# A change to a kernel

A Trainium2 kernel in Tile for eight cores. Each change is traced through the code before it is run; then its result is given, and at the end why.

## The inputs

From the reference program:

~~~python
kernel_name = 'mk_adaln_ffn_d2_seqx_r4_6b55d6'
~~~

The reference program's inputs, by name, type and shape, before any split over the cores:

~~~text
x: bfloat16 [16, 256, 512]
cond_2048: bfloat16 [16, 512]
L0_cond_rms_weight: bfloat16 [512]
L0_cond_Wk: bfloat16 [512, 512]
L0_cond_Wo: bfloat16 [512, 512]
L0_cond_ln_gamma: bfloat16 [512]
L0_cond_ln_beta: bfloat16 [512]
L0_ffn_w1: bfloat16 [2048, 512]
L0_ffn_w2: bfloat16 [2048, 512]
L0_ffn_w3: bfloat16 [512, 2048]
L1_ffn_Wr: bfloat16 [512, 8]
L1_ffn_We: bfloat16 [8, 512, 512]
L1_ffn_be: bfloat16 [8, 512]
~~~

## The kernel

This version passes the check below.

~~~python
from concourse import mybir
from concourse.masks import make_identity
F32 = mybir.dt.float32
BF16 = mybir.dt.bfloat16
F16 = mybir.dt.float16
U32 = mybir.dt.uint32
ALU = mybir.AluOpType
AF = mybir.ActivationFunctionType
AX = mybir.AxisListType
PE, DVE, ACT, POOL = mybir.EngineType.PE, mybir.EngineType.DVE, mybir.EngineType.Activation, mybir.EngineType.Pool
EIGHT = ("core_a", "core_b", "hbm")
GROUPS = [list(range(8))]
MAGIC = 1536.0
def input_shard_spec():
    return {
        "x": (EIGHT, None, None),
        "L0_ffn_w1": (EIGHT, None),
        "L0_ffn_w2": (EIGHT, None),
        "L0_ffn_w3": (None, EIGHT),
    }
def kernel(tc, ins, outs):
    nc = tc.nc
    x_d, cond_d = ins["x"], ins["cond_2048"]
    out_d = outs[0]
    V, S, G, T = nc.vector, nc.scalar, nc.gpsimd, nc.tensor
    with (
        tc.sbuf_pool(name="const", bufs=1) as cp,
        tc.sbuf_pool(name="work", bufs=2) as wp,
        tc.sbuf_pool(name="dual", bufs=2) as dp,
        tc.sbuf_pool(name="small", bufs=4) as sp,
        tc.psum_pool(name="pmm", bufs=4) as pmm,
        tc.psum_pool(name="ptr", bufs=2) as ptr,
        tc.psum_pool(name="pacc", bufs=2) as pacc,
    ):
        region = tc.manual_schedule(engines={PE, DVE, ACT, POOL})
        region.__enter__()
        st_cm = tc.sbuf_pool(name="start", bufs=1)
        stp = st_cm.__enter__()
        x_sb = cp.tile([128, 4, 512], BF16, name="x_sb")
        w12n = [stp.tile([128, 2, 512], BF16, name=f"w{k}n") for k in (1, 2)]
        w3n = stp.tile([128, 4, 256], BF16, name="w3n")
        wkn = stp.tile([128, 4, 512], BF16, name="wkn")
        won = stp.tile([128, 4, 512], BF16, name="won")
        condn = stp.tile([16, 512], BF16, name="condn")
        rmsn = stp.tile([4, 128], BF16, name="rmsn")
        gam = cp.tile([128, 512], BF16, name="gam")
        bet = cp.tile([128, 512], BF16, name="bet")
        wr = cp.tile([128, 4, 8], BF16, name="wr")
        be = cp.tile([8, 512], BF16, name="be")
        nc.sync.dma_start(out=x_sb[:], in_=x_d[:, :, :].rearrange("b (p t) c -> p b (t c)", t=2))
        nc.scalar.dma_start(out=condn[:], in_=cond_d[:, :])
        nc.scalar.dma_start(out=w12n[0][:], in_=ins["L0_ffn_w1"][:, :].rearrange("(j p) c -> p j c", p=128))
        nc.sync.dma_start(out=wkn[:], in_=ins["L0_cond_Wk"][:, :].rearrange("(a p) c -> p a c", p=128))
        nc.scalar.dma_start(out=w12n[1][:], in_=ins["L0_ffn_w2"][:, :].rearrange("(j p) c -> p j c", p=128))
        nc.sync.dma_start(out=rmsn[:], in_=ins["L0_cond_rms_weight"][:].rearrange("(a p) -> a p", p=128))
        nc.sync.dma_start(out=w3n[:], in_=ins["L0_ffn_w3"][:, :].rearrange("(a p) c -> p a c", p=128))
        nc.sync.dma_start(out=won[:], in_=ins["L0_cond_Wo"][:, :].rearrange("(a p) c -> p a c", p=128))
        nc.sync.dma_start(out=gam[:], in_=ins["L0_cond_ln_gamma"][:].partition_broadcast(128))
        nc.sync.dma_start(out=bet[:], in_=ins["L0_cond_ln_beta"][:].partition_broadcast(128))
        nc.sync.dma_start(out=wr[:], in_=ins["L1_ffn_Wr"][:, :].rearrange("(a p) e -> p a e", p=128))
        nc.sync.dma_start(out=be[:], in_=ins["L1_ffn_be"][:, :])
        sq = cp.tile([128, 512], BF16, name="sq")
        zb = stp.tile([128, 512], BF16, name="zb")
        V.memset(zb[:], 0.0)
        idb = cp.tile([128, 128], BF16, name="idb")
        make_identity(nc, idb[:])
        idh = cp.tile([128, 128], F16, name="idh")
        V.tensor_copy(idh[:], idb[:])
        id16 = cp.tile([16, 16], F32, name="id16")
        V.tensor_copy(id16[:], idb[0:16, 0:16])
        onesf = cp.tile([128, 128], F32, name="onesf")
        V.memset(onesf[:], 1.0)
        indf = cp.tile([128, 8], F32, name="indf")
        V.tensor_reduce(out=indf[:], in_=idb[:].rearrange("p (n k) -> p n k", k=16), axis=AX.X, op=ALU.add)
        ind = cp.tile([128, 8], BF16, name="ind")
        V.tensor_copy(ind[:], indf[:])
        mask2 = cp.tile([128, 64], BF16, name="mask2")
        V.tensor_tensor(out=mask2[:], in0=idb[:, 0:64], in1=idb[:, 64:128], op=ALU.add)
        iota8 = cp.tile([128, 8], F32, name="iota8")
        G.iota(iota8[:], pattern=[[1, 8]], base=0, channel_multiplier=0, allow_small_or_imprecise_dtypes=True)
        mhalf = cp.tile([128, 1], F32, name="mhalf")
        V.memset(mhalf[:], -0.5)
        coef = cp.tile([128, 8, 18], BF16, name="coef")
        V.memset(coef[:], 0.0)
        X = [cp.tile([128, 8, 136], BF16, name=f"X{b}") for b in range(2)]
        for b in range(2):
            V.memset(X[b][:, :, 0:8], 0.0)
        part = cp.tile([128, 3], F32, name="part")
        allpart = cp.tile([128, 8, 3], F32, name="allpart")
        w12 = [cp.tile([128, 8, 512], BF16, name=f"w12_{q}") for q in range(4)]
        w3 = [cp.tile([128, 8, 512], BF16, name=f"w3_{j}") for j in range(2)]
        sjs = [dp.tile([128, 2, 2, 4, 64], BF16, name="two") for j in range(2)]
        s12 = [sjs[q // 2][:, q % 2] for q in range(4)]
        s3 = [cp.tile([128, 512], BF16, name=f"s3_{j}") for j in range(2)]
        mw = cp.tile([128, 3], F32, name="mw")
        sw = cp.tile([128, 3], F32, name="sw")
        wq = [stp.tile([128, 2, 512], F16, name=f"wq{k}") for k in range(2)]
        w3q = stp.tile([128, 4, 256], F16, name="w3q")
        wkT = stp.tile([128, 4, 512], BF16, name="wkT")
        woT = stp.tile([128, 4, 512], BF16, name="woT")
        condT = cp.tile([128, 4, 16], F32, name="condT")
        qv = cp.tile([128, 4], F32, name="qv")
        W = cp.tile([128, 8, 18, 64], BF16, name="W")
        def bcast(cc, i, dst, src):
            cc.remote_dma_broadcast_einops(dst, src, remote_sem=cc.sems[i], repeat="R p c -> S p R c")
        def transpose_half(src, dst, hp, copy):
            pt = ptr.tile([128, 8, 128], BF16, name="tr")
            for h2 in range(2):
                for a in range(4):
                    T.transpose(pt[:, h2 * 4 + a], src[:, a, (2 * hp + h2) * 128:(2 * hp + h2 + 1) * 128], idb[:])
            copy(dst[:, 2 * hp:2 * hp + 2].rearrange("p a c -> p (a c)"), pt[:].rearrange("p a c -> p (a c)"))
        def rstd_pow(out, in_):
            G.tensor_tensor(out=out, in0=in_, in1=mhalf[0:out.shape[0], :], op=ALU.pow)
        def conv_weights(g, eng=G):
            eng.tensor_tensor(out=W[:, g], in0=mask2[:].unsqueeze(1).to_broadcast([128, 18, 64]),
                            in1=coef[:, g].unsqueeze(2).to_broadcast([128, 18, 64]), op=ALU.mult)
        cc_cm = tc.collective(replica_groups=GROUPS, shared_outs=[allpart[:], *[w[:] for w in w12], *[w[:] for w in w3]], sems=7)
        cc = cc_cm.__enter__()
        warm = pmm.tile([128, 512], F32, name="mm")
        def keep_warm(n):
            for _ in range(n):
                T.matmul(warm[:], lhsT=zb[:, 0:128], rhs=zb[:], start=True, stop=True)
        keep_warm(8)
        pbr = pacc.tile([128, 4, 16], F32, name="acc")
        for a in range(4):
            for b in range(2):
                for tt in range(2):
                    T.matmul(pbr[:, a, 8 * b:8 * b + 8], lhsT=x_sb[:, 2 * b + tt, a * 128:(a + 1) * 128], rhs=ind[:], start=(tt == 0), stop=(tt == 1))
        brf = stp.tile([128, 4, 16], F32, name="brf")
        V.tensor_copy(brf[:], pbr[:])
        br = stp.tile([128, 2, 4, 16], BF16, name="br")
        V.tensor_copy(br[:, 0], brf[:])
        V.tensor_tensor(out=br[:, 1], in0=brf[:], in1=br[:, 0], op=ALU.subtract)
        keep_warm(1)
        pcs = pacc.tile([128, 1024], BF16, name="acc")
        for a in range(4):
            T.transpose(pcs[:, a * 16:(a + 1) * 16], condn[:, a * 128:(a + 1) * 128], idb[0:16, 0:16])
        condn2 = woT[0:16, 2:4].rearrange("p a c -> p (a c)").rearrange("p (g s c) -> p g s c", g=8, s=2)
        for s in range(2):
            V.tensor_copy(condn2[:, :, s], condn[:].rearrange("p (g c) -> p g c", c=64))
        for g in range(8):
            T.transpose(pcs[:, 128 + 16 * g:144 + 16 * g], condn2[:, g].rearrange("p s c -> p (s c)"), idb[0:16, 0:16])
        V.tensor_copy(condT[:].rearrange("p a k -> p (a k)"), pcs[:, 0:64])
        taps = pcs[:, 128:256].rearrange("p (g k) -> p g k", k=16)
        V.tensor_copy(coef[0:64, :, 2:18], taps[0:64])
        V.tensor_copy(coef[64:128, :, 1:17], taps[64:128])
        conv_weights(0)
        conv_weights(1)
        S.activation(woT[:, 2 * 0:2 * 0 + 2], w12n[0][:], AF.Abs, accum_out=part[:, 0:1])
        transpose_half(wkn, wkT, 0, V.tensor_copy)
        transpose_half(wkn, wkT, 1, V.tensor_copy)
        S.activation(woT[:, 0:2], w12n[1][:], AF.Abs, accum_out=part[:, 1:2])
        V.tensor_reduce(out=part[:, 2:3], in_=w3n[:], axis=AX.XY, op=ALU.add, apply_absolute_value=True)
        bcast(cc, 0, allpart[:], part[:])
        pr = pacc.tile([128, 4], BF16, name="acc")
        T.transpose(pr[:], rmsn[:], idb[0:4, 0:4])
        keep_warm(3)
        V.tensor_tensor(out=qv[:], in0=pr[:], in1=condT[:, :, 1], op=ALU.mult)
        def project(wT):
            pk = pacc.tile([128, 4, 16], F32, name="acc")
            for kt in range(4):
                for i in range(2):
                    for a in range(4):
                        T.matmul(pk[:, kt], lhsT=wT[:, a, kt * 128:(kt + 1) * 128], rhs=br[:, i, a], start=(a + i == 0), stop=(a == 3 and i == 1))
            return pk
        pk = project(wkT)
        kqs = stp.tile([128, 2, 4, 16], F32, name="kqs")
        S.activation(kqs[:, 1], pk[:], AF.Square)
        V.tensor_tensor(out=kqs[:, 0], in0=pk[:], in1=qv[:].unsqueeze(2).to_broadcast([128, 4, 16]), op=ALU.mult)
        keep_warm(2)
        psc = pacc.tile([16, 2], F32, name="acc")
        for i in (1, 0):
            for kt in range(4):
                T.matmul(psc[:, i:i + 1], lhsT=kqs[:, i, kt], rhs=onesf[:, 0:1], start=(kt == 0), stop=(kt == 3))
        v16 = stp.tile([16, 3], F32, name="v16")
        V.tensor_scalar(out=v16[:, 0:1], in0=psc[:, 1:2], scalar1=1.0 / 512, scalar2=1e-6, op0=ALU.mult, op1=ALU.add)
        rstd_pow(v16[:, 1:2], v16[:, 0:1])
        V.tensor_tensor(out=v16[:, 2:3], in0=psc[:, 0:1], in1=v16[:, 1:2], op=ALU.mult)
        transpose_half(won, woT, 0, S.copy)
        transpose_half(won, woT, 1, V.tensor_copy)
        psb = pacc.tile([128, 16], F32, name="acc")
        T.matmul(psb[:], lhsT=v16[:, 2:3].to_broadcast([16, 128]), rhs=id16[:], start=True, stop=True)
        mx = stp.tile([128, 2], F32, name="mx")
        pb2 = psb[:].rearrange("p (b n) -> p b n", b=2)
        V.tensor_reduce(out=mx[:], in_=pb2, axis=AX.X, op=ALU.max)
        sc = stp.tile([128, 2, 8], F32, name="sc")
        V.tensor_tensor(out=sc[:], in0=pb2, in1=mx[:].unsqueeze(2).to_broadcast([128, 2, 8]), op=ALU.subtract)
        S.activation(sc[:], sc[:], AF.Exp)
        cc.wait_inc(cc.sems[0], 16, acquire=[allpart[:]])
        pm = pacc.tile([128, 24], F32, name="acc")
        T.matmul(pm[:], lhsT=onesf[:], rhs=allpart[:].rearrange("p r c -> p (r c)"), start=True, stop=True)
        V.tensor_reduce(out=mw[:], in_=pm[:].rearrange("p (r c) -> p c r", c=3), axis=AX.X, op=ALU.add)
        V.tensor_scalar(out=mw[:], in0=mw[:], scalar1=1.0 / (2048 * 512), scalar2=1e-5, op0=ALU.mult, op1=ALU.max)
        V.reciprocal(out=sw[:], in_=mw[:])
        def quant_w(dst, src, m):
            S.activation(dst, src, AF.Copy, scale=m, bias=MAGIC)
        def clip_w(dst):
            V.tensor_scalar(out=dst, in0=dst, scalar1=MAGIC - 1, scalar2=MAGIC + 1, op0=ALU.max, op1=ALU.min)
        for k in range(2):
            quant_w(wq[k][:, 0], w12n[k][:, 0], sw[:, k:k + 1])
        conv_weights(2)
        pP = project(woT)
        ssum = stp.tile([128, 2], F32, name="ssum")
        V.tensor_reduce(out=ssum[:], in_=sc[:], axis=AX.X, op=ALU.add)
        V.reciprocal(out=ssum[:], in_=ssum[:])
        at4 = stp.tile([128, 4, 16], F32, name="at4")
        V.tensor_tensor(out=at4[:], in0=pP[:], in1=sc[:].rearrange("p b n -> p (b n)").unsqueeze(1).to_broadcast([128, 4, 16]), op=ALU.mult)
        prf = stp.tile([128, 4, 2], F32, name="prf")
        V.tensor_reduce(out=prf[:], in_=at4[:].rearrange("p a (b n) -> p a b n", b=2), axis=AX.X, op=ALU.add)
        V.tensor_tensor(out=prf[:], in0=prf[:], in1=ssum[:].unsqueeze(1).to_broadcast([128, 4, 2]), op=ALU.mult)
        prh = stp.tile([128, 2, 4, 2], BF16, name="prh")
        V.tensor_copy(prh[:, 0], prf[:])
        V.tensor_tensor(out=prh[:, 1], in0=prf[:], in1=prh[:, 0], op=ALU.subtract)
        pproj = []
        def proj(b):
            pp = pacc.tile([128, 512], F32, name="acc")
            for a in range(4):
                for i in range(2):
                    T.matmul(pp[:, a * 128:(a + 1) * 128], lhsT=prh[:, i, a, b:b + 1].to_broadcast([128, 128]), rhs=idb[:], start=(i == 0), stop=(i == 1))
            pproj.append(pp)
        def trans12(j):
            for k in range(2):
                pt = ptr.tile([128, 8, 128], F16, name="tr")
                for it in range(4):
                    T.transpose(pt[:, it], wq[k][:, j, it * 128:(it + 1) * 128], idh[:])
                for u in range(2):
                    S.activation(s12[2 * j + u][:, k], pt[:, 0:4, u * 64:(u + 1) * 64], AF.Copy, bias=-MAGIC)
        def bcast12(j):
            for u in range(2):
                q = 2 * j + u
                bcast(cc, 1 + q, w12[q][:], s12[q].rearrange("p a b c -> p (a b c)"))
                cc.wait_inc(cc.sems[1 + q], 16, acquire=[w12[q][:]])
        w3_ready = {}
        def send3(j):
            pt = ptr.tile([128, 8, 128], F16, name="tr")
            for a in range(4):
                T.transpose(pt[:, a], w3q[:, a, j * 128:(j + 1) * 128], idh[:])
            w3_ready[j] = S.activation(s3[j][:], pt[:, 0:4].rearrange("p a b -> p (a b)"), AF.Copy, bias=-MAGIC)
            bcast(cc, 5 + j, w3[j][:], s3[j][:])
            cc.wait_inc(cc.sems[5 + j], 16, acquire=[w3[j][:]])
        def quant_v(ss, d, name):
            v = sp.tile([128, 1], F32, name=f"{name}_v")
            V.tensor_scalar(out=v[:], in0=ss, scalar1=1.0 / d, scalar2=1e-6, op0=ALU.mult, op1=ALU.add)
            r = sp.tile([128, 1], F32, name=f"{name}_r")
            rstd_pow(r[:], v[:])
            return r
        def quant_m(r, mxv, name):
            dq = sp.tile([128, 1], F32, name=f"{name}_dq")
            V.tensor_scalar(out=dq[:], in0=mxv, scalar1=r[:], scalar2=1e-5, op0=ALU.mult, op1=ALU.max)
            V.tensor_scalar(out=dq[:], in0=dq[:], scalar1=1.0 / 127, scalar2=None, op0=ALU.mult)
            qm = sp.tile([128, 1], F32, name=f"{name}_qm")
            V.reciprocal(out=qm[:], in_=dq[:])
            V.tensor_tensor(out=qm[:], in0=qm[:], in1=r[:], op=ALU.mult)
            return qm, dq
        xqT, dq_x, qxs = {}, {}, {}
        def norm(t, late):
            z = wp.tile([128, 512], F32, name="z", bufs=4)
            (G if late else V).tensor_tensor(out=z[:], in0=x_sb[:, t], in1=pproj[t // 2][:], op=ALU.add)
            yield
            st = sp.tile([128, 6], F32, name="st")
            V.bn_stats(out=st[:], in_=z[:])
            mv = sp.tile([128, 2], F32, name="mv")
            V.bn_aggr(out=mv[:], in_=st[:])
            ve = sp.tile([128, 1], F32, name="ve")
            V.tensor_scalar(out=ve[:], in0=mv[:, 1:2], scalar1=1e-6, scalar2=None, op0=ALU.add)
            rs = sp.tile([128, 1], F32, name="rs")
            rstd_pow(rs[:], ve[:])
            yield
            if late:
                nb = sp.tile([128, 1], F32, name="nb")
                V.tensor_scalar(out=nb[:], in0=mv[:, 0:1], scalar1=rs[:], scalar2=-1.0, op0=ALU.mult, op1=ALU.mult)
                S.activation(z[:], z[:], AF.Identity, scale=rs[:], bias=nb[:])
                G.tensor_tensor(out=z[:], in0=z[:], in1=gam[:], op=ALU.mult)
                G.tensor_tensor(out=z[:], in0=z[:], in1=bet[:], op=ALU.add)
            else:
                V.scalar_tensor_tensor(out=z[:], in0=z[:], scalar=mv[:, 0:1], in1=gam[:], op0=ALU.subtract, op1=ALU.mult)
                yield
                V.scalar_tensor_tensor(out=z[:], in0=z[:], scalar=rs[:], in1=bet[:], op0=ALU.mult, op1=ALU.add)
            mz = sp.tile([128, 1], F32, name="mz")
            V.tensor_reduce(out=mz[:], in_=z[:], axis=AX.X, op=ALU.max, apply_absolute_value=True)
            ss = sp.tile([128, 1], F32, name="ssx")
            S.activation(sq[:], z[:], AF.Square, accum_out=ss[:])
            r = quant_v(ss[:], 512, "qx")
            yield
            qm, dq = quant_m(r, mz[:], "qx")
            qx = wp.tile([128, 512], F16, name="qx")
            if late:
                S.activation(qx[:], z[:], AF.Copy, scale=qm[:], bias=MAGIC)
            else:
                V.tensor_scalar(out=qx[:], in0=z[:], scalar1=qm[:], scalar2=MAGIC, op0=ALU.mult, op1=ALU.add)
            qxs[t] = qx
            dd = cp.tile([128, 2], F32, name=f"dd{t}")
            V.tensor_tensor(out=dd[:], in0=dq[:].to_broadcast([128, 2]), in1=mw[:, 0:2], op=ALU.mult)
            dq_x[t] = dd
            yield
        npt = {}
        def norm_t(t, part=None):
            if part in (None, 0):
                npt[t] = ptr.tile([128, 8, 128], F16, name="tr")
                for a in range(4):
                    T.transpose(npt[t][:, a], qxs[t][:, a * 128:(a + 1) * 128], idh[:])
            if part in (None, 1):
                xqT[t] = cp.tile([128, 4, 128], BF16, name=f"xqT{t}")
                V.tensor_scalar(out=xqT[t][:], in0=npt[t][:, 0:4], scalar1=MAGIC + 127, scalar2=-MAGIC, op0=ALU.min, op1=ALU.add)
        hs, mxs, sss, hT = {}, {}, {}, {}
        def up_init(t):
            hs[t] = wp.tile([128, 2, 2, 512], BF16, name="h")
            mxs[t] = sp.tile([128, 4], F32, name="mxc")
            sss[t] = sp.tile([128, 4], F32, name="ssc")
        ups = {}
        def up(t, q, post=True):
            j, u = q // 2, q % 2
            h = hs[t]
            wv = w12[q][:].rearrange("p r (w i v) -> p r w i v", w=2, i=4)
            pa = pmm.tile([128, 512], F32, name="mm")
            for a in range(4):
                T.matmul(pa[:], lhsT=xqT[t][:, a], rhs=wv[:, :, 0, a], start=(a == 0), stop=(a == 3))
            pb = pmm.tile([128, 512], F32, name="mm")
            for a in range(4):
                T.matmul(pb[:], lhsT=xqT[t][:, a], rhs=wv[:, :, 1, a], start=(a == 0), stop=(a == 3))
            ups[t, q] = pa, pb
            if post:
                up_post(t, q)
        def up_post(t, q):
            j, u = q // 2, q % 2
            h = hs[t]
            pa, pb = ups.pop((t, q))
            sl = wp.tile([128, 512], F32, name="z", bufs=4)
            S.activation(sl[:], pa[:], AF.Silu, scale=dq_x[t][:, 0:1])
            V.scalar_tensor_tensor(out=h[:, j, u], in0=pb[:], scalar=dq_x[t][:, 1:2], in1=sl[:], op0=ALU.mult, op1=ALU.mult)
            V.tensor_reduce(out=mxs[t][:, q:q + 1], in_=h[:, j, u], axis=AX.X, op=ALU.max, apply_absolute_value=True)
            S.activation(sq[:, 0:512], h[:, j, u], AF.Square, accum_out=sss[t][:, q:q + 1])
        n0, n1, n2, n3 = (norm(t, t > 1) for t in range(4))
        clip_w(wq[0][:, 0])
        clip_w(wq[1][:, 0])
        proj(0)
        trans12(0)
        proj(1)
        keep_warm(6)
        bcast12(0)
        next(n0)
        pjs = cp.tile([128, 512], F32, name="pjs")
        S.copy(pjs[:], pproj[1][:])
        for k in range(2):
            quant_w(wq[k][:, 1], w12n[k][:, 1], sw[:, k:k + 1])
        next(n0)
        next(n0)
        next(n0)
        clip_w(wq[0][:, 1])
        clip_w(wq[1][:, 1])
        trans12(1)
        keep_warm(3)
        pp1, pproj[1] = pproj[1], pjs
        next(n2)
        next(n0)
        norm_t(0, 0)
        keep_warm(2)
        next(n1)
        norm_t(0, 1)
        bcast12(1)
        quant_w(w3q[:, 0:2], w3n[:, 0:2], sw[:, 2:3])
        quant_w(w3q[:, 2:4], w3n[:, 2:4], sw[:, 2:3])
        next(n1)
        next(n3)
        next(n1)
        clip_w(w3q[:])
        next(n1)
        up_init(0)
        up(0, 0, False)
        send3(0)
        send3(1)
        next(n2)
        next(n1)
        region.__exit__(None, None, None)
        region = tc.manual_schedule(engines={PE, POOL})
        region.__enter__()
        up_post(0, 0)
        cc_cm.__exit__(None, None, None)
        st_cm.__exit__(None, None, None)
        we_cm = tc.sbuf_pool(name="experts", bufs=1)
        wep = we_cm.__enter__()
        we = [wep.tile([128, 4, 512], BF16, name=f"we{e}") for e in range(8)]
        for e in range(8):
            ld = nc.sync.dma_start(out=we[e][:], in_=ins["L1_ffn_We"][e].rearrange("(a p) f -> p a f", p=128))
            tc.add_manual_dep(ld.ins, w3_ready[1].ins.name, mybir.DependencyInfo(mybir.DependencyClass.Sync, mybir.DependencyReason.DATA), reason="expert loads follow the weight exchange")
        x1 = cp.tile([128, 4, 512], BF16, name="x1")
        og = [cp.tile([128, 8, 512], BF16, name=f"og{t}") for t in range(4)]
        dys = {}
        def quant_h(t):
            ss = sp.tile([128, 1], F32, name="ssh")
            V.tensor_reduce(out=ss[:], in_=sss[t][:], axis=AX.X, op=ALU.add)
            mh = sp.tile([128, 1], F32, name="mh")
            V.tensor_reduce(out=mh[:], in_=mxs[t][:], axis=AX.X, op=ALU.max)
            qm, dq = quant_m(quant_v(ss[:], 2048, "qh"), mh[:], "qh")
            dys[t] = sp.tile([128, 1], F32, name="dy")
            V.tensor_tensor(out=dys[t][:], in0=dq[:], in1=mw[:, 2:3], op=ALU.mult)
            qh = wp.tile([128, 2, 8, 2, 64], F16, name="qh")
            for j in range(2):
                V.tensor_scalar(out=qh[:, j].rearrange("p r u v -> p u r v"), in0=hs[t][:, j].rearrange("p u (r v) -> p u r v", r=8),
                                scalar1=qm[:], scalar2=MAGIC, op0=ALU.mult, op1=ALU.add)
            return qh
        hTs = {}
        def down_t(t, qh):
            hT = hTs[t] = wp.tile([128, 2, 8, 128], BF16, name="hT")
            for j in range(2):
                pt = ptr.tile([128, 8, 128], F16, name="tr")
                for r in range(8):
                    T.transpose(pt[:, r], qh[:, j, r].rearrange("p u v -> p (u v)"), idh[:])
                V.tensor_scalar(out=hT[:, j], in0=pt[:], scalar1=MAGIC + 127, scalar2=-MAGIC, op0=ALU.min, op1=ALU.add)
        def down_m(t):
            hT = hTs[t]
            py = pacc.tile([128, 512], F32, name="acc")
            for j in range(2):
                for r in range(8):
                    T.matmul(py[:], lhsT=hT[:, j, r], rhs=w3[j][:, r], start=(j + r == 0), stop=(j == 1 and r == 7))
            V.scalar_tensor_tensor(out=x1[:, t], in0=py[:], scalar=dys[t][:], in1=x_sb[:, t], op0=ALU.mult, op1=ALU.add)
        pX = {}
        def to_phase(t):
            b, tt = t // 2, t % 2
            if tt == 0:
                pX[b] = ptr.tile([128, 8, 128], BF16, name="tr")
            for g in range(8):
                T.transpose(pX[b][64 * tt:64 * tt + 64, g], x1[:, t, g * 64:(g + 1) * 64], idb[:])
            S.copy(X[b][64 * tt:64 * tt + 64, :, 8:136], pX[b][64 * tt:64 * tt + 64])
        def conv(b):
            xc = dp.tile([128, 4, 2, 128], BF16, name="two")
            for half in range(2):
                pc = pmm.tile([128, 4, 128], F32, name="mm")
                for gg in range(4):
                    g = 4 * half + gg
                    for d in range(9):
                        T.matmul(pc[:, gg], lhsT=W[:, g, 16 - 2 * d:18 - 2 * d].rearrange("p s c -> p (s c)"),
                                 rhs=X[b][:, g, 8 - d:136 - d], start=(d == 0), stop=(d == 8))
                pv = pc[:].rearrange("p (a g) c -> p a g c", g=2)
                for s in range(2):
                    for g2 in range(2):
                        o = xc[64 * g2:64 * g2 + 64, 2 * half:2 * half + 2, s]
                        i = pv[64 * (1 - s):64 * (1 - s) + 64, :, g2]
                        if (g2 + s) % 2 == 0:
                            S.copy(o, i)
                        else:
                            V.tensor_copy(o, i)
            return xc
        pls = {}
        def router(t, xc):
            b = t // 2
            if t % 2 == 0:
                pls[b] = pacc.tile([128, 2, 8], F32, name="acc")
            pl = pls[b][:, t % 2]
            for a in range(4):
                T.matmul(pl, lhsT=xc[:, a, t % 2], rhs=wr[:, a], start=(a == 0), stop=(a == 3))
            lg = sp.tile([128, 8], F32, name="lg")
            V.tensor_copy(lg[:], pl)
            v8 = sp.tile([128, 8], F32, name="v8")
            V.max(out=v8[:], in_=lg[:])
            i8 = sp.tile([128, 8], U32, name="i8")
            V.max_index(out=i8[:], in_max=v8[:], in_values=lg[:])
            gi = sp.tile([128, 4], F32, name="gi")
            V.tensor_copy(gi[:, 0:2], i8[:, 0:2])
            dl = sp.tile([128, 1], F32, name="dl")
            V.tensor_tensor(out=dl[:], in0=v8[:, 0:1], in1=v8[:, 1:2], op=ALU.subtract)
            th = sp.tile([128, 1], F32, name="th")
            S.activation(th[:], dl[:], AF.Tanh, scale=0.5)
            V.tensor_scalar(out=gi[:, 2:3], in0=th[:], scalar1=0.5, scalar2=0.5, op0=ALU.mult, op1=ALU.add)
            V.tensor_scalar(out=gi[:, 3:4], in0=th[:], scalar1=-0.5, scalar2=0.5, op0=ALU.mult, op1=ALU.add)
            g1 = sp.tile([128, 8], F32, name="g1")
            V.tensor_scalar(out=g1[:], in0=iota8[:], scalar1=gi[:, 0:1], scalar2=gi[:, 2:3], op0=ALU.is_equal, op1=ALU.mult)
            gt = cp.tile([128, 8], F32, name=f"gt{t}")
            V.tensor_scalar(out=gt[:], in0=iota8[:], scalar1=gi[:, 1:2], scalar2=gi[:, 3:4], op0=ALU.is_equal, op1=ALU.mult)
            V.tensor_tensor(out=gt[:], in0=gt[:], in1=g1[:], op=ALU.add)
            gb = sp.tile([128, 8], BF16, name="gb")
            V.tensor_copy(gb[:], gt[:])
            return gt, gb
        def gate_t(t, gb):
            pg = ptr.tile([8, 128], BF16, name="tr")
            T.transpose(pg[:], gb[:], idb[:])
            gT = cp.tile([8, 128], BF16, name=f"gT{t}")
            V.tensor_copy(gT[:], pg[:])
            return gT
        accs, outs_t = {}, {}
        def moe(t, xc, gt, experts, gb=None, c=slice(0, 512)):
            n = c.stop - c.start
            if t not in accs:
                accs[t] = wp.tile([128, 512], F32, name="macc")
                outs_t[t] = wp.tile([128, 512], BF16, name="o")
            acc, o = accs[t], outs_t[t]
            for e in experts:
                pe = pmm.tile([128, n], F32, name="mm")
                for a in range(4):
                    T.matmul(pe[:], lhsT=xc[:, a, t % 2], rhs=we[e][:, a, c], start=(a == 0), stop=(a == 3))
                V.scalar_tensor_tensor(out=(o[:, c] if e == 7 else acc[:, c]), in0=pe[:], scalar=gt[:, e:e + 1],
                                       in1=(x1[:, t, c] if e == 0 else acc[:, c]), op0=ALU.mult, op1=ALU.add)
                if e == 2 and gb is not None:
                    gTs[t] = gate_t(t, gb)
                if e == 6:
                    pbe = pacc.tile([128, n], F32, name="acc")
                    T.matmul(pbe[:], lhsT=gTs[t][:], rhs=be[:, c], start=True, stop=True)
                    V.tensor_tensor(out=acc[:, c], in0=pbe[:], in1=acc[:, c], op=ALU.add)
        gTs = {}
        def store(co, i, t, c=slice(0, 512)):
            b, tt = t // 2, t % 2
            co.wait_inc(co.sems[i], 16, acquire=[og[t][:, :, c]])
            nc.sync.dma_start(out=out_d[:, :, c].rearrange("(r b) (p q) c -> b q p r c", b=2, q=2)[b, tt], in_=og[t][:, :, c])
        with tc.collective(replica_groups=GROUPS, shared_outs=[g[:] for g in og], sems=5, stream="out") as co:
            up_init(1)
            up(0, 1)
            norm_t(1)
            next(n2)
            up(1, 0)
            next(n3)
            next(n2)
            next(n3)
            next(n3)
            up(1, 1)
            up(0, 2)
            up(1, 2)
            norm_t(2)
            up(0, 3)
            q0 = quant_h(0)
            up(1, 3)
            q1 = quant_h(1)
            for g in range(3, 8):
                conv_weights(g)
            up_init(2)
            up(2, 0)
            norm_t(3)
            up(2, 1)
            down_t(0, q0)
            up(2, 2)
            down_m(0)
            down_t(1, q1)
            up(2, 3)
            q2 = quant_h(2)
            down_m(1)
            up_init(3)
            up(3, 0)
            to_phase(0)
            to_phase(1)
            up(3, 1)
            down_t(2, q2)
            xc0 = conv(0)
            down_m(2)
            gt0, gb0 = router(0, xc0)
            gt1, gb1 = router(1, xc0)
            up(3, 2)
            to_phase(2)
            up(3, 3)
            q3 = quant_h(3)
            moe(0, xc0, gt0, range(0, 5), gb0)
            down_t(3, q3)
            moe(0, xc0, gt0, range(5, 7))
            down_m(3)
            moe(0, xc0, gt0, range(7, 8))
            bcast(co, 0, og[0][:], outs_t[0][:])
            to_phase(3)
            moe(1, xc0, gt1, range(0, 2))
            xc1 = conv(1)
            moe(1, xc0, gt1, range(2, 4), gb1)
            gt2, gb2 = router(2, xc1)
            gt3, gb3 = router(3, xc1)
            moe(1, xc0, gt1, range(4, 8))
            bcast(co, 1, og[1][:], outs_t[1][:])
            moe(2, xc1, gt2, range(8), gb2)
            bcast(co, 2, og[2][:], outs_t[2][:])
            lo, hi = slice(0, 256), slice(256, 512)
            moe(3, xc1, gt3, range(8), gb3, lo)
            bcast(co, 3, og[3][:, :, lo], outs_t[3][:, lo])
            moe(3, xc1, gt3, range(8), None, hi)
            bcast(co, 4, og[3][:, :, hi], outs_t[3][:, hi])
            for t in range(3):
                store(co, t, t)
            store(co, 3, 3, lo)
            store(co, 4, 3, hi)
        we_cm.__exit__(None, None, None)
        region.__exit__(None, None, None)
~~~

## The check

Each version is built for the chip and then run in the instruction-level simulator with its race detector on. The run must end, and the outputs must be finite and agree with the reference within bounds. A version can fail by a data race, a semaphore race, a deadlock, NaN or inf, wrong values, a read of memory that it has not written, or a refusal by the build. The simulator fills memory that was never written with NaN and refuses most reads of bytes that still belong to an earlier tile. Tile gives a tile its slot at its first write; tiles of one tag take their slots in the order in which the code first writes them, while other ready work may be reordered; a deadlock over slots is found when the kernel is built. The race detector takes semaphore waits and drains, with what follows from them, as order. Queue order serves between TensorE's matmuls and transposes, except in the row-tile case below; on another engine it does not order a compute instruction's write after an earlier compute instruction's read, whatever the distance. It also counts as data races, when nothing orders them, two engines on one PSUM bank and 32-partition quadrant, reads included; two matmuls from different row tiles of one tiling mode into one bank and quadrant; and two Pool instructions in which different Q7 cores both read or both write the same 16 partitions, the cores being counted from each operand's start partition. A wait on an engine's compute instruction covers its earlier compute instructions. Most reads of SBUF or PSUM bytes last written under another tensor's name are refused, padding included.

## Change 1, to the kernel above

~~~diff
--- before.py
+++ after.py
@@ -101,8 +101,11 @@
         condT = cp.tile([128, 4, 16], F32, name="condT")
         qv = cp.tile([128, 4], F32, name="qv")
         W = cp.tile([128, 8, 18, 64], BF16, name="W")
+        sent = {12: [], 13: []}
         def bcast(cc, i, dst, src):
-            cc.remote_dma_broadcast_einops(dst, src, remote_sem=cc.sems[i], repeat="R p c -> S p R c")
+            done = 12 if i < 7 else 13
+            cc.remote_dma_broadcast_einops(dst, src, remote_sem=cc.sems[i], repeat="R p c -> S p R c", local_sem=cc.sems[done])
+            sent[done].append(nc.gpsimd.remote_dma_broadcast_local_sem_inc)
         def transpose_half(src, dst, hp, copy):
             pt = ptr.tile([128, 8, 128], BF16, name="tr")
             for h2 in range(2):
@@ -114,7 +117,8 @@
         def conv_weights(g, eng=G):
             eng.tensor_tensor(out=W[:, g], in0=mask2[:].unsqueeze(1).to_broadcast([128, 18, 64]),
                             in1=coef[:, g].unsqueeze(2).to_broadcast([128, 18, 64]), op=ALU.mult)
-        cc_cm = tc.collective(replica_groups=GROUPS, shared_outs=[allpart[:], *[w[:] for w in w12], *[w[:] for w in w3]], sems=7)
+        og = [cp.tile([128, 8, 512], BF16, name=f"og{t}") for t in range(4)]
+        cc_cm = tc.collective(replica_groups=GROUPS, shared_outs=[allpart[:], *[w[:] for w in w12], *[w[:] for w in w3], *[g[:] for g in og]], sems=14)
         cc = cc_cm.__enter__()
         warm = pmm.tile([128, 512], F32, name="mm")
         def keep_warm(n):
@@ -375,7 +379,6 @@
         region = tc.manual_schedule(engines={PE, POOL})
         region.__enter__()
         up_post(0, 0)
-        cc_cm.__exit__(None, None, None)
         st_cm.__exit__(None, None, None)
         we_cm = tc.sbuf_pool(name="experts", bufs=1)
         wep = we_cm.__enter__()
@@ -384,7 +387,6 @@
             ld = nc.sync.dma_start(out=we[e][:], in_=ins["L1_ffn_We"][e].rearrange("(a p) f -> p a f", p=128))
             tc.add_manual_dep(ld.ins, w3_ready[1].ins.name, mybir.DependencyInfo(mybir.DependencyClass.Sync, mybir.DependencyReason.DATA), reason="expert loads follow the weight exchange")
         x1 = cp.tile([128, 4, 512], BF16, name="x1")
-        og = [cp.tile([128, 8, 512], BF16, name=f"og{t}") for t in range(4)]
         dys = {}
         def quant_h(t):
             ss = sp.tile([128, 1], F32, name="ssh")
@@ -497,79 +499,81 @@
                     T.matmul(pbe[:], lhsT=gTs[t][:], rhs=be[:, c], start=True, stop=True)
                     V.tensor_tensor(out=acc[:, c], in0=pbe[:], in1=acc[:, c], op=ALU.add)
         gTs = {}
-        def store(co, i, t, c=slice(0, 512)):
+        def store(cc, i, t, c=slice(0, 512)):
             b, tt = t // 2, t % 2
-            co.wait_inc(co.sems[i], 16, acquire=[og[t][:, :, c]])
+            cc.wait_inc(cc.sems[i], 16, acquire=[og[t][:, :, c]])
             nc.sync.dma_start(out=out_d[:, :, c].rearrange("(r b) (p q) c -> b q p r c", b=2, q=2)[b, tt], in_=og[t][:, :, c])
-        with tc.collective(replica_groups=GROUPS, shared_outs=[g[:] for g in og], sems=5, stream="out") as co:
-            up_init(1)
-            up(0, 1)
-            norm_t(1)
-            next(n2)
-            up(1, 0)
-            next(n3)
-            next(n2)
-            next(n3)
-            next(n3)
-            up(1, 1)
-            up(0, 2)
-            up(1, 2)
-            norm_t(2)
-            up(0, 3)
-            q0 = quant_h(0)
-            up(1, 3)
-            q1 = quant_h(1)
-            for g in range(3, 8):
-                conv_weights(g)
-            up_init(2)
-            up(2, 0)
-            norm_t(3)
-            up(2, 1)
-            down_t(0, q0)
-            up(2, 2)
-            down_m(0)
-            down_t(1, q1)
-            up(2, 3)
-            q2 = quant_h(2)
-            down_m(1)
-            up_init(3)
-            up(3, 0)
-            to_phase(0)
-            to_phase(1)
-            up(3, 1)
-            down_t(2, q2)
-            xc0 = conv(0)
-            down_m(2)
-            gt0, gb0 = router(0, xc0)
-            gt1, gb1 = router(1, xc0)
-            up(3, 2)
-            to_phase(2)
-            up(3, 3)
-            q3 = quant_h(3)
-            moe(0, xc0, gt0, range(0, 5), gb0)
-            down_t(3, q3)
-            moe(0, xc0, gt0, range(5, 7))
-            down_m(3)
-            moe(0, xc0, gt0, range(7, 8))
-            bcast(co, 0, og[0][:], outs_t[0][:])
-            to_phase(3)
-            moe(1, xc0, gt1, range(0, 2))
-            xc1 = conv(1)
-            moe(1, xc0, gt1, range(2, 4), gb1)
-            gt2, gb2 = router(2, xc1)
-            gt3, gb3 = router(3, xc1)
-            moe(1, xc0, gt1, range(4, 8))
-            bcast(co, 1, og[1][:], outs_t[1][:])
-            moe(2, xc1, gt2, range(8), gb2)
-            bcast(co, 2, og[2][:], outs_t[2][:])
-            lo, hi = slice(0, 256), slice(256, 512)
-            moe(3, xc1, gt3, range(8), gb3, lo)
-            bcast(co, 3, og[3][:, :, lo], outs_t[3][:, lo])
-            moe(3, xc1, gt3, range(8), None, hi)
-            bcast(co, 4, og[3][:, :, hi], outs_t[3][:, hi])
-            for t in range(3):
-                store(co, t, t)
-            store(co, 3, 3, lo)
-            store(co, 4, 3, hi)
+        up_init(1)
+        up(0, 1)
+        norm_t(1)
+        next(n2)
+        up(1, 0)
+        next(n3)
+        next(n2)
+        next(n3)
+        next(n3)
+        up(1, 1)
+        up(0, 2)
+        up(1, 2)
+        norm_t(2)
+        up(0, 3)
+        q0 = quant_h(0)
+        up(1, 3)
+        q1 = quant_h(1)
+        cc.wait_inc(cc.sems[12], sum(sent[12]), acquire_for_writing=[part[:], *[s[:] for s in sjs], *[s[:] for s in s3]], block_collective=True)
+        for g in range(3, 8):
+            conv_weights(g)
+        up_init(2)
+        up(2, 0)
+        norm_t(3)
+        up(2, 1)
+        down_t(0, q0)
+        up(2, 2)
+        down_m(0)
+        down_t(1, q1)
+        up(2, 3)
+        q2 = quant_h(2)
+        down_m(1)
+        up_init(3)
+        up(3, 0)
+        to_phase(0)
+        to_phase(1)
+        up(3, 1)
+        down_t(2, q2)
+        xc0 = conv(0)
+        down_m(2)
+        gt0, gb0 = router(0, xc0)
+        gt1, gb1 = router(1, xc0)
+        up(3, 2)
+        to_phase(2)
+        up(3, 3)
+        q3 = quant_h(3)
+        moe(0, xc0, gt0, range(0, 5), gb0)
+        down_t(3, q3)
+        moe(0, xc0, gt0, range(5, 7))
+        down_m(3)
+        moe(0, xc0, gt0, range(7, 8))
+        bcast(cc, 7 + 0, og[0][:], outs_t[0][:])
+        to_phase(3)
+        moe(1, xc0, gt1, range(0, 2))
+        xc1 = conv(1)
+        moe(1, xc0, gt1, range(2, 4), gb1)
+        gt2, gb2 = router(2, xc1)
+        gt3, gb3 = router(3, xc1)
+        moe(1, xc0, gt1, range(4, 8))
+        bcast(cc, 7 + 1, og[1][:], outs_t[1][:])
+        moe(2, xc1, gt2, range(8), gb2)
+        bcast(cc, 7 + 2, og[2][:], outs_t[2][:])
+        lo, hi = slice(0, 256), slice(256, 512)
+        moe(3, xc1, gt3, range(8), gb3, lo)
+        bcast(cc, 7 + 3, og[3][:, :, lo], outs_t[3][:, lo])
+        moe(3, xc1, gt3, range(8), None, hi)
+        bcast(cc, 7 + 4, og[3][:, :, hi], outs_t[3][:, hi])
+        for t in range(3):
+            store(cc, 7 + t, t)
+        store(cc, 7 + 3, 3, lo)
+        store(cc, 7 + 4, 3, hi)
+        cc.wait_inc(cc.sems[13], sum(sent[13]), block_collective=True)
+        cc_cm.__exit__(None, None, None)
         we_cm.__exit__(None, None, None)
         region.__exit__(None, None, None)
~~~

### Trace

1. The diff, hunk by hunk.
 - `bcast` gains `local_sem=cc.sems[done]`, with `done` 12 for `i < 7` and 13 otherwise, and appends an increment to `sent`.
 - The four `og` tiles (8 x 512 x 2 = 8192 bytes each, tag per t, pool `const`) are created before the first collective. They join its `shared_outs`, and `sems` becomes 14.
 - `cc_cm.__exit__` leaves its place after `up_post(0, 0)`.
 - The later `og` line is removed.
 - `store` takes `cc`. The second collective is dissolved, and its semaphores 0 to 4 become 7 to 11.
 - After `quant_h(1)` comes a wait on `sems[12]` with `acquire_for_writing` of `part`, `sjs` and `s3`. At the end comes a wait on `sems[13]` with no acquire, then the exit.

2. Semaphore indices and counts. `bcast(cc, 0, ...)`, then `1 + q` for q = 0..3, then `5 + j` for j = 0, 1, makes seven sends on 12. `7 + 0` to `7 + 4` makes five on 13. The highest index is 13, and `sems=14` covers it. Each of `sems[0]` to `sems[11]` gets one broadcast and one wait of 16, the first use being `sems[0]` for `allpart` and the last `sems[11]` for the high half of `og[3]`. This agrees.

3. Can a partial set of sends satisfy either local wait? `sum(sent[12])` is evaluated after all seven appends, so it is the whole total. `sum(sent[13])` is evaluated after all five. The Trainium skill's DMA page warns that two DMAs in flight on one semaphore can fill each other's counts at an intermediate value, and that only the full count means all landed. Both waits ask for the full count, so that warning does not bite them. No wait stands between the first and fifth send on 13.

4. Does the first wait stop its own producers? All seven sends are issued in the first region. The wait follows `quant_h(1)` and stands before `conv_weights(3)`, so none of the counted sends lies behind it. The five sends on 13 also precede the last wait. No cycle arises here.

5. Space. `og` is 32768 bytes, and its pool `const` is open beside `start` before and after the change. `start` holds:
 - `w12n` 4096, `w3n` 2048, `wkn` 4096, `won` 4096, `condn` 1024, `rmsn` 256 and `zb` 1024, which is 16640;
 - `wq` 4096, `w3q` 2048, `wkT` 4096 and `woT` 4096, giving 30976;
 - `brf` 256, `br` 256 and `kqs` 512, giving 32000;
 - small tiles of about 0.5 to 1 KiB, giving 32480 to 33024.
 `experts` holds 8 x 4096 = 32768 and already coexists with `og` in the passing code. At that point `x1` (4096) and the `gT` tiles are also needed, and they too are in `const`. `const` holds the same tiles as before the change, so the move fits.

6. Does removing the mid-kernel exit let a peer write `og` too early? `og` is in `const`, shares no slot with `start`, and is declared in `shared_outs` at entry. The only writers are the remote broadcasts, and the only readers are the `store` DMAs behind `acquire=[og[t][:, :, c]]`. The two halves of `og[3]` have separate semaphores, 10 and 11, and disjoint columns. This closes.

7. Sources of the first group. `sjs[0]` and `sjs[1]` are the two slots of tag `two`. `xc0 = conv(0)` writes the first slot again and `xc1` the second. What orders these writes after the sends' reads is the `sems[12]` wait with `acquire_for_writing=[part[:], *[s[:] for s in sjs], *[s[:] for s in s3]]`. It stands before `conv(0)`, so the reuse is ordered after the sends have finished reading. `part` and `s3` are not written again. The first group closes.

8. Sources of the second group. `outs_t[t]` is `wp.tile([128, 512], BF16, name="o")` in a pool with `bufs=2`. The first trips: `outs_t[0]` takes slot 0 at its e = 7 write, and `outs_t[1]` takes slot 1. The middle trip: `outs_t[2]` is written at e = 7 of `moe(2, ...)` and needs slot 0, which `bcast(cc, 7 + 0, og[0][:], outs_t[0][:])` reads. The last: `outs_t[3]` needs slot 1, which send 8 reads, and it is written at e = 7 of the low half.

9. What orders the write of `outs_t[2]` after that read? In the version before, the sends named no local semaphore, so their completion was followed without a line in the kernel. Now the completion goes to `cc.sems[13]`. The only wait on it is `cc.wait_inc(cc.sems[13], sum(sent[13]), block_collective=True)`. That stands after all moe work and all stores, and it names no `outs_t`. `sems[7]` is waited on in `store(cc, 7 + 0, 0)`, which counts an arrival into this core's `og`, and that too comes after the moe calls.

10. Could another chain cover it? `moe(2)` is DVE work behind PE matmuls, and nothing in them waits on the send. Pool has only issued the broadcast, and the DMA page of the Trainium skill puts completion at the full semaphore count, not at issue. So the DVE write `out=o[:, c]` at e = 7 has no printed wait behind the DMA read of slot 0. If the slot were instead held until the collective is done, `moe(2)` would stand before the release it needs, which would be a slot deadlock. Whether the builder still follows a send's read by itself when `local_sem` is given is not in the printed lines. The explicit `acquire_for_writing` on the first group suggests that it is left to the kernel.

11. Weighing. Counts, indices, space, `og` and the `two` slots hold. The exposed place is the reuse of the two `o` slots by `outs_t[2]` and `outs_t[3]`, where the wait that covers sends 7 and 8 comes only at the end. The likely outcome is a data race between the send reading `outs_t[0]` and DVE writing `outs_t[2]`. A slot deadlock is second, and a pass remains possible if sends are still tracked.

Verdict before the run: it fails with a data race (chance of passing: 36 in 100).

### Result

The version failed with a data race.

~~~text
concourse.bass_interp.WorkerRaceCondition: Worker process crashed during simulation: 1 (exit code 1), 2 (exit code 1), 3 (exit code 1), 4 (exit code 1), 5 (exit code 1), 6 (exit code 1), 7 (exit code 1), 8 (exit code 1)
Worker 1 raised bass_rust.RaceCondition: Single-core race (core 0)
WRITE(o_1599) without proper synchronization with prior op READ(o_1301) that updates collective_13_88 to 16, but this WRITE only waited on collective_13_88 >= 0. The prior op reads the source of core 0's remote-DMA group 8: 1 of 8 directions arrived; core 0 semaphore 108: arrival value 2, this WRITE is ordered after 0 (semaphore values counted in increments since the start of the program).
Prior Instruction I-1396 :  PL RemoteDMABroadcastHostgenTriggerAnt wait:S[DVE_88]>=218 out=[dt.bfloat16@og0_196_set:[[4096, 128], [1, 4096]]] in=[dt.bfloat16@o_1301_set:[[512, 128], [1, 512]]] contiguous_bytes=1024 remote_sem=108 remote_sem_name=collective_7_88 local_sem_update=SyncUpdate(sync_type='semaphore', id=114, ant_name='collective_13_88', update_mode='sem-add-imm', update_value=16, update_reg=None) src_stride_d=0 src_stride_i=262144 src_stride_j=0 dst_stride_s=1024 dst_stride_i=262144 dst_stride_j=0 dim_i=128 dim_j=1 dst_shared=False cce=0 cce_dtype=0 replica_group_size=8 port_peer_on [cut]
Current Instruction I-1654 : DVE TensorScalarPtr wait:S[DVE_88]>=263 out=[dt.bfloat16@o_1599_set:[[512, 128], [1, 512]]] in=[dt.float32@mm_1649_set:[[512, 128], [1, 512]], dt.float32@gt2_1540_set+7:[[8, 128], [1, 1]], dt.float32@macc_1598_set:[[512, 128], [1, 512]]] op0=AluOpType.mult reverse0=False op1=AluOpType.add reverse1=False apply_transpose=False is_tensor_scalar_addr=False is_scalar_tensor_tensor=True is_tensor_tensor_scan=False negate_second_output=False  update:S[DVE_88]++1 layer=timed_kernel
Prior Instruction Traceback:
File "kernel.py", line 556, in kernel
bcast(cc, 7 + 0, og[0][:], outs_t[0][:])
File "kernel.py", line 107, in bcast
[cut]
~~~

## Trying a fix

Steps 8 to 10 found it. The send I-1396 reads `o_1301`, which is `outs_t[0]`, and adds 16 to `collective_13_88`. DVE I-1654 writes `o_1599`, which is `outs_t[2]`, ordered after count 0 only. Send 8 leaves `outs_t[3]` exposed likewise.

~~~diff
--- before.py
+++ after.py
@@ -563,4 +563,5 @@
         moe(1, xc0, gt1, range(4, 8))
         bcast(cc, 7 + 1, og[1][:], outs_t[1][:])
+        cc.wait_inc(cc.sems[13], sum(sent[13]), acquire_for_writing=[outs_t[0][:], outs_t[1][:]], block_collective=True)
         moe(2, xc1, gt2, range(8), gb2)
         bcast(cc, 7 + 2, og[2][:], outs_t[2][:])
@@ -574,5 +575,5 @@
         store(cc, 7 + 3, 3, lo)
         store(cc, 7 + 4, 3, hi)
-        cc.wait_inc(cc.sems[13], sum(sent[13]), block_collective=True)
+        cc.wait_inc(cc.sems[13], sum(sent[13][2:]), block_collective=True)
         cc_cm.__exit__(None, None, None)
         we_cm.__exit__(None, None, None)
~~~

The new wait counts exactly the first two sends and precedes the creation of `outs_t[2]` and `outs_t[3]`, so both slot reuses wait for those reads. Blocking holds the three later sends behind it, which keeps their increments out of its count. The last wait announces only those three, so the total remains five sends. Space is unchanged. The risk is that the split count is handled otherwise, or that a later fault was hidden. Chance of passing: 86 in 100.

The patched version passed the check.

The pass confirms that two waits on `sems[13]`, for two sends and then three, are accepted, and that no later fault was hidden; it was not run on a chip. Both hunks ran together, so neither is proven alone. It cures the reuse and keeps the single collective. It orders a little more than needed: the write of `outs_t[2]` needs only send 7 but also waits for send 8. The last three sends read tiles whose writes already wait, so holding them on Pool delays no send beyond that.

## Why change 1 failed

What decides is how far a `wait_inc` reaches, a rule settled from the tools' source. It declares that the count will come. It holds this core's later accesses of the buffers it names (later writes only, under `acquire_for_writing`) and, with `block_collective=True`, this collective's later sends, signals and waits on Pool. The closing wait of change 1 named no buffer and came last, so it held no DVE write. The passing kernel's sends have no `local_sem`; there Tile likely tracks the read itself.

A chip could be harmed too: the Trainium skill's big-picture page calls unsynced concurrent access to one memory a real hazard, and peers could receive parts of the output of t = 2 as that of t = 0 if the send were still reading.

The trace in hindsight. The forecast was right. Step 8 and what step 9 says of the closing wait decided it, and these hold. The recounts hold too: seven sends on 12, five on 13, highest index 13 under `sems=14`, 32000 bytes before the small tiles.

Steps 9 and 10 rested on a guess about builder tracking, both for the passing kernel and for sends given a `local_sem`. The result settles the second: no wait for that send's read stood before the DVE write, and the slot deadlock weighed in step 10 did not occur. How the version before was protected stays unprinted. The pair for `outs_t[3]` over `outs_t[1]`, also named, is not in the message; the wait added in the patched version names both sources.

To carry over. When a broadcast with `repeat=` is given its own `local_sem`, find for every source buffer the next write that overlaps the bytes the send reads, and check that this write is ordered after a wait whose count covers that send and every earlier send on the same semaphore not yet counted, with the increments of later sends kept out of its count. Naming the buffer in `acquire_for_writing` or `acquire` gives that order, and so does any other chain from such a wait to the write. A closing wait does not cover rotations of a two-slot tag that happen earlier.
